# A change to a kernel

A Trainium2 kernel in raw Bass. Each change is traced through the code before it is run; then its result is given, and at the end why.

## The inputs

From the reference program:

~~~python
kernel_name = 'mk_cond_resid_d2_seqx_r4_52c477'
_drawn_inputs = setup_inputs
def setup_inputs(seed: int=0):
    np.random.seed(seed)
    _w = jnp.asarray
    def _rec_inputs():
        import jax
        import jax.numpy as jnp
        _rk = jax.random.key(seed)
        x = -0.000125 + 0.9999 * jax.random.normal(jax.random.fold_in(_rk, 1), (8, 256, 1024), jnp.float32)
        _lenS = 256 - jax.random.randint(jax.random.fold_in(_rk, 7), (8,), 0, max(1, 256 // 4) + 1, jnp.int32)
        _lenS2 = 256 - jax.random.randint(jax.random.fold_in(_rk, 8), (8,), 0, max(1, 256 // 4) + 1, jnp.int32)
        itok_B_0_7 = jax.random.randint(jax.random.fold_in(_rk, 11), (8,), 0, 8, jnp.int32)
        itok_B_0_15 = jax.random.randint(jax.random.fold_in(_rk, 12), (8,), 0, 16, jnp.int32)
        return (x, itok_B_0_7, itok_B_0_15)
    x, itok_B_0_7, itok_B_0_15 = _rec_inputs()
    def _L0_cond_setup():
        import jax, jax.numpy as jnp
        import numpy as np
        TOP_K = 2
        LANG_BIAS = 5.0
        SCALING = 32.0 / 16.0
        LANGUAGE_PAD_ID = -1
        key = jax.random.key(seed)
        ks = jax.random.split(key, 6)
        B, T, D, O, E, R = (4, 512, 1024, 1024, 8, 16)
        x = jax.random.normal(ks[0], (B, T, D), dtype=jnp.float32)
        language_ids = jax.random.randint(ks[1], (B,), 0, E).astype(jnp.int64)
        W = jax.random.normal(ks[2], (O, D), dtype=jnp.float32) * (1.0 / np.sqrt(D))
        Wr = jax.random.normal(ks[3], (E, D), dtype=jnp.float32) * (1.0 / np.sqrt(D))
        A = jax.random.normal(ks[4], (E, R, D), dtype=jnp.float32) * (1.0 / np.sqrt(D))
        Bm = jax.random.normal(ks[5], (O, R), dtype=jnp.float32) * 0.0
        Bm = jnp.broadcast_to(Bm, (E, O, R)) + jax.random.normal(ks[5], (E, O, R), dtype=jnp.float32) * 0.02
        return {'x': x, 'language_ids': language_ids, 'W': W, 'Wr': Wr, 'A': A, 'B': Bm}
    _L0_cond_all = _L0_cond_setup()
    _L0_cond_in = {k: v for k, v in _L0_cond_all.items() if k in ('W', 'Wr', 'A', 'B')}
    del _L0_cond_all
    def _L1_cond_setup():
        import jax, jax.numpy as jnp
        import numpy as np
        MAX_LORAS = 16
        IN, OUT = (1024, 1024)
        B, S = (8, 512)
        key = jax.random.key(seed)
        k1, k2, k3 = jax.random.split(key, 3)
        x = jax.random.normal(k1, (B, S, IN), dtype=jnp.float32)
        adapter_ids = jax.random.randint(k2, (B,), 0, MAX_LORAS)
        weight = jax.random.normal(k3, (MAX_LORAS, OUT, IN), dtype=jnp.float32) * 0.02
        return {'x': x, 'adapter_ids': adapter_ids, 'weight': weight}
    _L1_cond_all = _L1_cond_setup()
    _L1_cond_in = {k: v for k, v in _L1_cond_all.items() if k in ('weight',)}
    del _L1_cond_all
    return {'x': x, 'itok_B_0_7': itok_B_0_7, 'itok_B_0_15': itok_B_0_15, 'L0_cond_W': _L0_cond_in['W'], 'L0_cond_Wr': _L0_cond_in['Wr'], 'L0_cond_A': _L0_cond_in['A'], 'L0_cond_B': _L0_cond_in['B'], 'L1_cond_weight': _L1_cond_in['weight']}
def setup_inputs(seed=0):
    import zlib
    import numpy as np
    out = dict(_drawn_inputs(seed))
    spreads = {}
    factors = {'L0_cond_Wr': 4.977}
    for name, (base, spread) in spreads.items():
        noise = np.random.default_rng([zlib.crc32(name.encode()), seed]).standard_normal(out[name].shape)
        drawn = base * np.exp(spread * noise) if base else spread * noise
        out[name] = jnp.asarray(drawn.astype(out[name].dtype))
    for name, factor in factors.items():
        out[name] = (out[name] * factor).astype(out[name].dtype)
    return out
~~~

## The kernel

This version passes the check below. Parts that the changes do not touch are left out, as marked.

~~~python
import concourse.bass as bass
from concourse import mybir
from contextlib import ExitStack
def cond_resid_kernel(nc, x, lang_ids, adapter_ids, w0, wr, a, b, w1, out):
    F32 = mybir.dt.float32
    F32R = mybir.dt.float32r
    I32 = mybir.dt.int32
    U32 = mybir.dt.uint32
    ALU = mybir.AluOpType
    ACT = mybir.ActivationFunctionType
    NB, T, D = x.shape
    E, R, _ = a.shape
    NA = w1.shape[0]
    P = 128
# ... lines 15 to 17 left out
    M = D // P
    HM = M // 2
    HALF = 512
    XT = HALF // P
    TT = T // P
    SPANS = NB * T // (2 * HALF)
    ER = E * R
    FC = ER + E
    LANG_BIAS = 5.0
    SCALING = 2.0
    GATE_STEPS = 10
# ... lines 29 to 40 left out
    def x_item(s, h, t):
        return ("x", s, h, t)
    GROUPS = 3
# ... lines 44 to 49 stand in the diff
    EARLY_TURNS = 8
    LOADS = ([("a",)] + [x_item(0, 0, t) for t in range(XT)] + [("w", m) for m in range(HM)] +
             [x_item(0, 1, t) for t in range(XT)] + [("w", m) for m in range(HM, M)] + [("b",)] +
             [x_item(1, h, t) for h in range(2) for t in range(XT)])
    N_LOADS = len(LOADS)
    SLOT = {item: k % RAW for k, item in enumerate(LOADS)}
    for n in range(NW1):
        SLOT["w1", n] = (N_LOADS + n) % RAW if n < EARLY else (n - EARLY + RAW) % RAW1
    ALL_LOADS = LOADS + [("w1", n) for n in range(NW1)]
    TURN_AT = {item: k for k, item in enumerate(ALL_LOADS)}
    FILLS, BEFORE = {}, {}
    for s in range(RAW1):
        here = [item for item in ALL_LOADS if SLOT[item] == s]
        for k, item in enumerate(here):
            FILLS[item] = k + 1
            BEFORE[item] = here[k - 1] if k else None
    PIECES = [("xt", t) for t in range(XT)] + [("wt", r) for r in range(HM)]
    PIECES += [("x", 0, 6, t) for t in range(XT)] + [("u", 6, r) for r in range(HM)]
    PIECES += [("u", 7, r) for r in range(HM)] + [("x", 0, 7, k) for k in range(HM)] + [("b",), ("bd",)]
    for i in (5, 4, 3):
        PIECES += [("u", i, r) for r in range(HM)] + [("x", 0, i, k) for k in range(HM)]
    for i in ORDER:
        PIECES += [("x", 1, i, k) for k in range(HM)]
    PIECE_AT = {p: k for k, p in enumerate(PIECES)}
    RING = 8
    UNITS = []
# ... lines 76 to 81 left out
    UNIT_AT = {u: n for n, u in enumerate(UNITS)}
    x_rows = x.rearrange("n t d -> (n t) d")
    out_rows = out.rearrange("n t d -> (n t) d")
# ... lines 85 to 91 stand in the diff
            return ctx.enter_context(nc.sbuf_tensor(name, shape, dt))
        def sem(name):
            return ctx.enter_context(nc.semaphore(name))
        OP = HM * HALF
        W_SHAPE, X_SHAPE, RING_SHAPE = [P, 10 * OP], [P, M, D], [P, RING, HALF]
        with nc.sbuf_tensor("weights_f32", W_SHAPE, F32) as weights_f, \
                nc.sbuf_tensor("turned_w_f32", X_SHAPE, F32) as turned_wf, \
                nc.sbuf_tensor("tokens_f32", X_SHAPE, F32) as tokens_f, \
                nc.sbuf_tensor("ring_f32", RING_SHAPE, F32) as ring_f:
            pass
        weights, turned_w = sb("weights", W_SHAPE, F32R), sb("turned_w", X_SHAPE, F32R)
        tokens, ring = sb("tokens", X_SHAPE, F32R), sb("ring", RING_SHAPE, F32R)
        sums13 = sb("sums13", [P, HM, HALF])
        sums2 = sb("sums2", [P, HM, HALF])
# ... lines 106 to 110 left out
        stage = sb("stage", [P, 2, D])
# ... lines 112 to 118 left out
        GT = 2 * XT
# ... lines 120 to 132 left out
        def u_whole(i, low):
            at = op_at(f"{i}{'hl'[low]}")
            return weights[:, at:at + OP].rearrange("p (r f) -> p r f", r=HM)
        def quarter_w(i, r, of=turned_wf):
            return of[:, r + (HM if i in (4, 5) else 0), (HALF if i in (3, 4) else 0):][:, 0:HALF]
# ... lines 138 to 143 left out
        b_turned = weights_f[:, op_at("3h"):op_at("3h") + D]
        bd_sum = weights_f[:, op_at("3h") + D:op_at("3h") + D + HALF]
        def s2_sum(r):
            return sums2[:, r]
        t2_early = weights_f[:, op_at("4h"):op_at("4h") + OP].rearrange("p (m f) -> p m f", m=HM)
        def quarter_x(h, m, of=tokens_f):
            return of[:, h * XT:(h + 1) * XT, m * P:(m + 1) * P]
        def half_x(h, t, last):
            return tokens_f[:, h * XT + t, last * HALF:(last + 1) * HALF]
# ... lines 153 to 155 left out
        def unit(s, i, k, low, of=ring):
            return of[:, UNIT_AT[s, i, k, low] % RING].rearrange("p (t f) -> p t f", t=XT)
# ... lines 158 to 166 left out
        def sides(p):
            kind = p[0]
# ... lines 169 to 188 left out
            src = unit(s, i, k, 1, ring_f) if i == 6 else own_place(i, k, tokens_f)
            return src, x_part(s, i, k, 0), x_part(s, i, k, 1)
        def main_bank(s, r):
            return banks[:, (4 * s + r) % 8, :]
        def side_bank(s, r):
            return banks[:, (4 * s + 4 + r) % 8, :]
        def feature_bank(s, h, t):
            return (0 if s else 4) + 2 * h + t // 2
        def features_of(s, h):
            at = feature_bank(s, h, 0)
            return banks[:, at:at + 2, 0:2 * FC]
# ... lines 200 to 205 stand in the diff
        def scratch(k):
            at = GT * FC + k * GT * E
            return spare[:, at:at + GT * E].rearrange("p (j e) -> p j e", j=GT)
# ... lines 209 to 219 left out
        t1_done = sem("t1_done")
        t2_done = sem("t2_done")
        t3_done = sem("t3_done")
        t4_done = sem("t4_done")
        s1_done = sem("s1_done")
        s2_done = sem("s2_done")
        s3_done = sem("s3_done")
        s4_done = sem("s4_done")
        bd_summed = sem("bd_summed")
        hi_done = sem("hi_done")
        lo_done = sem("lo_done")
        steps = sem("steps")
        featured = sem("featured")
# ... lines 233 to 240 left out
        lora_done = sem("lora_done")
        p1_copied = sem("p1_copied")
        p1_added = sem("p1_added")
# ... lines 244 to 252 stand in the diff
        l1_ready = sem("l1_ready")
        l1_copied = sem("l1_copied")
        stored = [sem(f"stored{s}") for s in range(OUTS)]
        def quarter_at(s, quarter, r):
            return 16 * s + HM * QUARTERS.index(quarter) + r
        def added_at(s, quarter, r):
            return 12 * s + HM * ADDED.index(quarter) + r
        def featured_at(s, h, t):
            return GT * s + XT * h + t
        def w1_part(g, low):
            if g % GROUPS == 2:
                return turned_w[:, HM * low:HM * (low + 1)].rearrange("p s (m f) -> p (s m) f", m=2)
            at = 4 * OP * (g % GROUPS) + 2 * OP * low
# ... lines 266 to 269 left out
        TURN_SLOT = [n % 2 if n < EARLY_TURNS else (n - EARLY_TURNS + 2) % W1_TURNS for n in range(NW1)]
        TURN_BEFORE = [max((k for k in range(n) if TURN_SLOT[k] == TURN_SLOT[n]), default=None) for n in range(NW1)]
# ... lines 272 to 280 stand in the diff
        def l1_bank(o):
            return banks[:, (o + 4) % 8, :]
        block = ctx.enter_context(nc.Block())
        @block.sync
        def _(sp):
# ... lines 286 to 290 left out
            def load(item):
                if BEFORE[item]:
                    sp.wait_ge(transposed, TURN_AT[BEFORE[item]] + 1)
                if item[0] == "b":
                    for c in range(Q):
                        sp.dma_start(raw_tile(SLOT[item])[c * S:(c + 1) * S, :].rearrange("p (e f) -> p e f", e=E // Q),
                                     b_pairs[c]).then_inc(raw_loaded[SLOT[item]], 16)
                elif item[0] == "a":
                    fill(item, a_rows[:, :].rearrange("(q s) d -> s q d", s=S))
                elif item[0] == "x":
                    t0 = item[1] * 2 * HALF + item[2] * HALF + item[3] * P
                    fill(item, x_rows[t0:t0 + P, :].rearrange("(q s) d -> s q d", s=S))
                else:
                    fill(item, w0.rearrange("(q m s) d -> m s q d", m=M, s=S)[item[1]])
            def load_w1(n):
                item = ("w1", n)
                if BEFORE[item]:
                    sp.wait_ge(transposed, TURN_AT[BEFORE[item]] + 1)
# ... lines 309 to 355 stand in the diff
            nc.gpsimd.memset(wr_raw, 0.0).then_inc(wr_zeroed, 1)
            nc.gpsimd.memset(ident[:], 0.0).then_inc(consts, 1)
# ... lines 358 to 362 left out
            def add_ones(item):
                m = item[1] % M
                spot = raw_tile(SLOT[item]).rearrange("p (q j) -> p q j", q=Q)[:, :, m * S:(m + 1) * S]
# ... lines 366 to 418 stand in the diff
        def _(dve):
            def turn(item):
                src = raw_tile(SLOT[item])
                if item[0] == "w":
                    dve.wait_ge(ones_added, item[1] + 1)
                    dst = turned_wf[:, item[1]]
                else:
                    dve.wait_ge(raw_loaded[SLOT[item]], FILLS[item] * (Q * 16))
                if item[0] == "b":
                    dve.wait_ge(steps, product_end(0, 2))
                    nc.vector.transpose(b_turned.rearrange("p (m q k) -> p k q m", m=M, q=Q),
                                        src.rearrange("p (e k r) -> p k e r", e=E // Q, r=R)).then_inc(transposed, 1)
                    return
                if item[0] == "a":
                    nc.vector.transpose(fac[:, :, 0:ER].rearrange("p m (q s) -> p q m s", q=Q),
                                        src.rearrange("p (q m j) -> p q m j", q=Q, m=M)).then_inc(transposed, 1)
                    return
                if item[0] == "x":
                    if item[1] == 1:
                        dve.wait_ge(steps, product_end(0, 3 if item[2] else 4))
                    dst = tokens_f[:, item[2] * XT + item[3]]
                nc.vector.transpose(dst.rearrange("p (m q s) -> p q m s", m=M, q=Q),
                                    src.rearrange("p (q m j) -> p q m j", q=Q, m=M)).then_inc(transposed, 1)
            def low(p):
                dve.wait_ge(hi_done, PIECE_AT[p] + 1)
                if p[0] == "u" and p[1] == 4:
                    dve.wait_ge(s1_done, p[2] + 1)
                if p[0] == "u" and p[1] == 7:
                    dve.wait_ge(s2_done, p[2] + 1)
                if p[0] == "x" and p[2] == 3:
                    dve.wait_ge(t3_done, (p[1] + 1) * XT)
                _, high_part, low_part = sides(p)
                nc.vector.tensor_tensor(low_part, sides(p)[0], high_part.bitcast(F32), ALU.subtract).then_inc(lo_done, 1)
# ... lines 452 to 457 stand in the diff
                    dst, b22, t1 = t2_early[:, :, k * P:(k + 1) * P], half_x(1, k, 1), half_x(0, k, 0)
                    b22, t1 = (v.rearrange("p (m f) -> p m f", m=HM) for v in (b22, t1))
                else:
                    dve.wait_ge(t1_done, 2 * XT)
# ... lines 462 to 471 stand in the diff
                a11, a21 = quarter_w(7, r), quarter_w(5, r)
                nc.vector.tensor_tensor(a11, a11, a21, ALU.subtract).then_inc(s3_done, 1)
            def make_s2(r):
                dve.wait_ge(s3_done, r + 1)
                nc.vector.tensor_tensor(s2_sum(r), quarter_w(4, r), quarter_w(7, r), ALU.subtract).then_inc(s2_done, 1)
            def make_gates(s):
                at = lambda step: s * GATE_STEPS + step
                dve.wait_ge(h_copied, 2 * s + 2)
                nc.vector.tensor_tensor(
# ... lines 481 to 483 left out
                    ALU.add).then_inc(gate_steps, 1)
# ... lines 485 to 518 left out
            def gT_low(s):
                dve.wait_ge(gT_hi_done, s + 1)
                nc.vector.tensor_tensor(gT_lo[:], gT_ps(s), gT_hi[:].bitcast(F32), ALU.subtract).then_inc(gT_done, 1)
            def add_p1(s, r):
                dve.wait_ge(steps, product_end(s, 2, r))
                dve.wait_ge(p1_copied, HM * s + r + 1)
                nc.vector.tensor_tensor(sums13[:, r], side_bank(s, r), sums13[:, r], ALU.add).then_inc(p1_added, 1)
            def add_up(s, quarter, r):
                dve.wait_ge(lora_done, quarter_at(s, quarter, r) + 1)
                if quarter == "11":
                    dve.wait_ge(p1_added, HM * s + r + 1)
                elif quarter == "22":
# ... lines 531 to 544 stand in the diff
                if TURN_BEFORE[n] is not None:
# ... lines 546 to 548 left out
                nc.vector.transpose(w1_turn(n).rearrange("p (m q s) -> p q m s", m=M, q=Q),
                                    raw_tile(SLOT[item]).rearrange("p (q m j) -> p q m j", q=Q, m=M))\
                    .then_inc(transposed, 1)
            def low_w1(n):
                dve.wait_ge(w1_hi_done, n + 1)
                nc.vector.tensor_tensor(w1_dest(n, 1), w1_turn(n).rearrange("p (m f) -> p m f", m=M),
                                        w1_dest(n, 0).bitcast(F32), ALU.subtract).then_inc(w1_ready, 1)
# ... lines 556 to 567 left out
            nc.vector.tensor_tensor(bias[:], iota_f[:].unsqueeze(1).to_broadcast([P, NB, E]),
                                    lang_f[:].unsqueeze(2).to_broadcast([P, NB, E]), ALU.is_equal).then_inc(setup, 1)
# ... lines 570 to 576 left out
            turn(("w", 1))
            low(("wt", 0))
            turn(("w", 2))
            low(("wt", 1))
            turn(("w", 3))
# ... lines 582 to 595 stand in the diff
            make_s3(0)
            make_s2(0)
            turn(("w", 5))
# ... lines 599 to 606 left out
            turn(("w", 7))
# ... lines 608 to 628 stand in the diff
                    low_w1(0)
# ... lines 630 to 708 stand in the diff
            make_gates(1)
            low(("x", 1, 7, 1))
            low(("x", 1, 7, 2))
# ... lines 712 to 729 stand in the diff
            act.wait_ge(wr_zeroed, 1)
# ... lines 731 to 734 left out
            def high(p):
                kind = p[0]
                if kind == "xt":
                    act.wait_ge(transposed, TURN_AT[x_item(0, 0, p[1])] + 1)
                elif kind == "wt":
                    act.wait_ge(transposed, TURN_AT["w", p[1]] + 1)
# ... lines 741 to 761 left out
                else:
# ... lines 763 to 771 left out
                    else:
                        act.wait_ge(transposed, TURN_AT[x_item(s, 1 if i == 3 else 0, XT - 1)] + 1)
                    if UNIT_AT[s, i, k, 0] >= RING:
                        last = UNITS[UNIT_AT[s, i, k, 0] - RING]
                        act.wait_ge(steps, k_end(*last[0:3]))
                    if i in (1, 2):
                        last = UNITS[UNIT_AT[s, i, k, 1] - RING]
                        act.wait_ge(steps, k_end(*last[0:3]))
                nc.scalar.activation(sides(p)[1], sides(p)[0], ACT.Copy).then_inc(hi_done, 1)
            def highs(kind, *which):
                for r in range(HM):
                    high((kind, *which, r))
# ... lines 784 to 791 stand in the diff
                act.wait_ge(drop_ready, s + 1)
                nc.scalar.activation(second[:], drop[:], ACT.Exp).then_inc(second_ready, 1)
            def gT_high(s):
                act.wait_ge(gT_turned, s + 1)
                if s:
                    act.wait_ge(lora_done, 16)
                nc.scalar.activation(gT_hi[:], gT_ps(s), ACT.Copy).then_inc(gT_hi_done, 1)
# ... lines 799 to 829 stand in the diff
                elif row == 1:
# ... lines 831 to 842 stand in the diff
                if g < GROUPS:
                    act.wait_ge(steps, product_end(1, (2, 4, 3)[g]))
                else:
                    act.wait_ge(l1_ready, (g - GROUPS + 1) * TT)
                nc.scalar.activation(w1_dest(n, 0), w1_turn(n).rearrange("p (m f) -> p m f", m=M), ACT.Copy)\
                    .then_inc(w1_hi_done, 1)
            def put_out(o):
                row, half, t = o // (2 * TT), o // TT % 2, o % TT
# ... lines 851 to 857 stand in the diff
                                     l1_bank(o).rearrange("p (k q s) -> p q k s", q=Q, k=HM),
                                     ACT.Copy).then_inc(l1_copied, 1)
                act.wait_ge(l1_copied, o + 1)
                dst = out_rows[row * T + t * P:row * T + (t + 1) * P, :]\
                    .rearrange("p (q h f) -> h p q f", q=Q, h=2)[half]
                act.dma_start(dst, sums13[:, s].rearrange("p (q f) -> p q f", q=Q)).then_inc(stored[s], 16)
# ... lines 864 to 875 left out
            high(("x", 0, 6, 2))
            copy_p1(0, 3)
            high(("x", 0, 6, 3))
            copy_h(0, 1)
# ... lines 880 to 945 stand in the diff
            high(("x", 1, 7, 0))
            exponentials(1)
            high(("x", 1, 7, 1))
            high(("x", 1, 7, 2))
            high(("x", 1, 7, 3))
            for r in range(HM):
                copy_u2(1, r)
# ... lines 953 to 971 stand in the diff
        def _(pe):
# ... lines 973 to 975 left out
            def features(s, h):
                if s == 0 and h == 0:
# ... lines 978 to 984 stand in the diff
                    for m in range(M):
                        mm = nc.tensor.matmul(ps, xT[:, m, :], fac[:, m, 0:FC], start=m == 0, stop=m == M - 1)
                    mm.then_inc(featured, 1)
# ... lines 988 to 1033 left out
            def span(s):
# ... lines 1035 to 1049 left out
                product(s, 3, lambda r: pe.wait_ge(summed_up, added_at(s, "22", r) + 1), False, side_bank)
                pe.wait_ge(lo_done, PIECE_AT["bd",] + 1)
# ... lines 1052 to 1059 left out
            features(1, 1)
            product(1, 1, lambda r: pe.wait_ge(summed_up, added_at(0, "12", r) + 1), True, main_bank)
# ... lines 1062 to 1075 stand in the diff
                            pe.wait_ge(l1_copied, o - 7)
                        tok = slice(t * P, (t + 1) * P)
                        for m in range(M):
                            x_hi, x_lo = x1_part(row, 0)[:, m, tok], x1_part(row, 1)[:, m, tok]
# ... lines 1080 to 1104 left out
~~~

## The check

Each version is built for the chip and then run in the instruction-level simulator with its race detector on. The run must end, and the outputs must be finite and agree with the reference within bounds. A version can fail by a data race, a semaphore race, a deadlock, NaN or inf, wrong values, a read of memory that it has not written, or a refusal by the build. The simulator fills memory that was never written with NaN and refuses most reads of bytes that still belong to an earlier tile.

## Change 1, to the kernel above

~~~diff
--- before.py
+++ after.py
@@ -44,6 +44,7 @@
     NW1 = NB * M
     L1_OUTS = NB * 2 * TT
     OUTS = 4
+    KEPT = 4
     RAW = 3
     RAW1 = 5
     EARLY = 9
@@ -85,7 +86,7 @@
     a_rows = a.rearrange("e r d -> (e r) d")
     w1_rows = w1.rearrange("n o i -> (n o) i")
     b_pairs = b.rearrange("(c e) (s k) r -> c s e (k r)", c=Q, s=S)
-    x1_kept = nc.dram_tensor("x1_kept", [M, P, 2, NB * T], F32, kind="Internal").ap()
+    x1_kept = nc.dram_tensor("x1_kept", [NB, P, M, T], F32, kind="Internal").ap()
     ctx = ExitStack()
     with ctx:
         def sb(name, shape, dt=F32):
@@ -200,6 +201,8 @@
         def gT_ps(s):
             at = 0 if s else 4
             return banks[:, at:at + 2, :]
+        def kept_slot(e):
+            return stage[:].rearrange("p a (b f) -> p (a b) f", b=2)[:, e % KEPT]
         wr_raw = sums2[:, 0, 0:2 * P]
         spare = stage[:].rearrange("p s f -> p (s f)")
         h_all = spare[:, 0:GT * FC].rearrange("p (j f) -> p j f", j=GT)
@@ -244,9 +247,10 @@
         u2_copied = sem("u2_copied")
         u3_copied = sem("u3_copied")
         summed_up = sem("summed_up")
+        c21_copied = sem("c21_copied")
+        kept = [sem(f"kept{s}") for s in range(KEPT)]
         x1_hi_done = sem("x1_hi_done")
-        x1_lo_done = sem("x1_lo_done")
-        kept = [sem(f"kept{s}") for s in range(2)]
+        x1_ready = sem("x1_ready")
         x1_loaded = [sem(f"x1_loaded{s}") for s in range(2)]
         w1_hi_done = sem("w1_hi_done")
         w1_ready = sem("w1_ready")
@@ -272,9 +276,11 @@
         def w1_turn(n):
             at = 8 * OP + TURN_SLOT[n] * D
             return weights_f[:, at:at + D]
+        def x1_place(row, low, of=tokens):
+            at = (row % 2) * XT + (0 if low else 2)
+            return of[:, at:at + 2]
         def x1_part(row, low):
-            at = (row % 2) * XT + 2 * low
-            return tokens[:, at:at + 2].rearrange("p s (m f) -> p (s m) f", m=HM)
+            return x1_place(row, low).rearrange("p s (m f) -> p (s m) f", m=HM)
         def raw_tile(slot):
             return raw[:, slot] if slot < RAW else ring_f[:, 2 * (slot - RAW):2 * (slot - RAW) + 2]\
                 .rearrange("p s f -> p (s f)")
@@ -309,47 +315,11 @@
                 else:
                     sp.wait_ge(steps, product_end(1, 3))
                 fill(item, w1_rows[bass.ds(ids[n // M] * D, D), :].rearrange("(q m s) d -> m s q d", m=M, s=S)[n % M])
-            def keep(s, quarter, r):
-                e = quarter_at(s, quarter, r)
-                m = r + (HM if quarter[0] == "2" else 0)
-                t0 = s * 2 * HALF + (HALF if quarter[1] == "2" else 0)
-                sp.wait_ge(x1_lo_done, e + 1)
-                sp.dma_start(x1_kept[m, :, :, t0:t0 + HALF], stage[:, e % 2].rearrange("p (h f) -> p h f", h=2))\
-                    .then_inc(kept[e % 2], 16)
-            def keep_all(s, quarter):
-                for r in range(HM):
-                    keep(s, quarter, r)
-            for item in LOADS[:LOADS.index(x_item(1, 0, RAW))]:
+            for item in LOADS:
                 load(item)
             sp.wait_ge(adapters_loaded, 16)
             ids = [sp.value_load(adapters[0:1, r:r + 1], min_val=0, max_val=NA - 1) for r in range(NB)]
-            keep_all(0, "11")
-            keep_all(0, "22")
-            load(x_item(1, 0, 3))
-            load(x_item(1, 1, 0))
-            load(x_item(1, 1, 1))
-            load(x_item(1, 1, 2))
-            keep_all(0, "21")
-            load(x_item(1, 1, 3))
-            keep_all(0, "12")
-            for n in range(5):
-                load_w1(n)
-            keep_all(1, "11")
-            load_w1(5)
-            load_w1(6)
-            load_w1(7)
-            keep_all(1, "22")
-            load_w1(8)
-            keep_all(1, "21")
-            load_w1(9)
-            load_w1(10)
-            keep(1, "12", 0)
-            keep(1, "12", 1)
-            load_w1(11)
-            keep(1, "12", 2)
-            load_w1(12)
-            keep(1, "12", 3)
-            for n in range(13, NW1):
+            for n in range(NW1):
                 load_w1(n)
         @block.gpsimd
         def _(pool):
@@ -366,53 +336,10 @@
                 pool.wait_ge(raw_loaded[SLOT[item]], FILLS[item] * (Q * 16))
                 nc.gpsimd.tensor_tensor(spot, spot, ident[:].rearrange("p (q j) -> p q j", q=Q), ALU.add)\
                     .then_inc(ones_added, 1)
-            def make_t1(s, t):
-                pool.wait_ge(transposed, TURN_AT[x_item(s, 1, t)] + 1)
-                pool.wait_ge(featured, featured_at(s, 0, t) + 1)
-                pool.wait_ge(lo_done, PIECE_AT[("x", 1, 1, HM - 1) if s else ("xt", t)] + 1)
-                nc.gpsimd.tensor_tensor(half_x(0, t, 0), half_x(1, t, 0), half_x(0, t, 0), ALU.subtract)\
-                    .then_inc(t1_done, 1)
-            def make_t3(s, t):
-                pool.wait_ge(featured, featured_at(s, 1, t) + 1)
-                nc.gpsimd.tensor_tensor(half_x(1, t, 0), half_x(1, t, 1), half_x(1, t, 0), ALU.subtract)\
-                    .then_inc(t3_done, 1)
-            def make_s4(r):
-                pool.wait_ge(s2_done, r + 1)
-                a12 = quarter_w(3, r)
-                nc.gpsimd.tensor_tensor(a12, a12, s2_sum(r), ALU.subtract).then_inc(s4_done, 1)
-            def make_t4(t):
-                pool.wait_ge(t2_done, t + 1)
-                b21 = half_x(0, t, 1).rearrange("p (m f) -> p m f", m=HM)
-                nc.gpsimd.tensor_tensor(b21, b21, t2_early[:, :, t * P:(t + 1) * P], ALU.subtract)\
-                    .then_inc(t4_done, 1)
-            def sum_bd():
-                pool.wait_ge(transposed, TURN_AT["b",] + 1)
-                nc.gpsimd.tensor_tensor(bd_sum, b_turned[:, 0:HALF], b_turned[:, HALF:D], ALU.subtract)\
-                    .then_inc(bd_summed, 1)
-            def make_s1(r):
-                pool.wait_ge(s3_done, r + 1)
-                a21, a22 = quarter_w(5, r), quarter_w(4, r)
-                nc.gpsimd.tensor_tensor(a21, a21, a22, ALU.add).then_inc(s1_done, 1)
             for m in range(HM):
                 add_ones(("w", m))
-            for t in range(XT):
-                make_t1(0, t)
             for r in range(HM):
                 add_ones(("w", HM + r))
-            pool.wait_ge(s2_done, HM)
-            for t in range(XT):
-                make_t3(0, t)
-            for r in range(HM):
-                make_s4(r)
-            sum_bd()
-            for r in range(HM):
-                make_s1(r)
-            for t in range(XT):
-                make_t4(t)
-            for t in range(XT):
-                make_t1(1, t)
-            for t in range(XT):
-                make_t3(1, t)
             for n in range(NW1):
                 add_ones(("w1", n))
         @block.vector
@@ -452,6 +379,12 @@
             def lows(kind, *which):
                 for r in range(HM):
                     low((kind, *which, r))
+            def make_t1(s, t):
+                dve.wait_ge(transposed, TURN_AT[x_item(s, 1, t)] + 1)
+                dve.wait_ge(featured, featured_at(s, 0, t) + 1)
+                dve.wait_ge(lo_done, PIECE_AT[("x", 1, 1, HM - 1) if s else ("xt", t)] + 1)
+                nc.vector.tensor_tensor(half_x(0, t, 0), half_x(1, t, 0), half_x(0, t, 0), ALU.subtract)\
+                    .then_inc(t1_done, 1)
             def make_t2(s, k):
                 if s == 0:
                     dve.wait_ge(t1_done, k + 1)
@@ -462,10 +395,31 @@
                     dve.wait_ge(steps, k_end(*UNITS[UNIT_AT[1, 6, k, 1] - RING][0:3]))
                     dst, b22, t1 = unit(1, 6, k, 1, ring_f), quarter_x(1, HM + k), quarter_x(0, k)
                 nc.vector.tensor_tensor(dst, b22, t1, ALU.subtract).then_inc(t2_done, 1)
-            def make_t4(k):
-                dve.wait_ge(t2_done, HM + k + 1)
-                b21 = quarter_x(0, HM + k)
-                nc.vector.tensor_tensor(b21, b21, unit(1, 6, k, 1, ring_f), ALU.subtract).then_inc(t4_done, 1)
+            def make_t3(s, t):
+                dve.wait_ge(featured, featured_at(s, 1, t) + 1)
+                dve.wait_ge(t1_done, s * XT + t + 1)
+                nc.vector.tensor_tensor(half_x(1, t, 0), half_x(1, t, 1), half_x(1, t, 0), ALU.subtract)\
+                    .then_inc(t3_done, 1)
+            def make_t4(s, k):
+                dve.wait_ge(t2_done, s * HM + k + 1)
+                if s == 0:
+                    b21 = half_x(0, k, 1).rearrange("p (m f) -> p m f", m=HM)
+                    t2 = t2_early[:, :, k * P:(k + 1) * P]
+                else:
+                    b21, t2 = quarter_x(0, HM + k), unit(1, 6, k, 1, ring_f)
+                nc.vector.tensor_tensor(b21, b21, t2, ALU.subtract).then_inc(t4_done, 1)
+            def sum_bd():
+                nc.vector.tensor_tensor(bd_sum, b_turned[:, 0:HALF], b_turned[:, HALF:D], ALU.subtract)\
+                    .then_inc(bd_summed, 1)
+            def make_s1(r):
+                dve.wait_ge(s3_done, r + 1)
+                dve.wait_ge(s2_done, r + 1)
+                a21, a22 = quarter_w(5, r), quarter_w(4, r)
+                nc.vector.tensor_tensor(a21, a21, a22, ALU.add).then_inc(s1_done, 1)
+            def make_s4(r):
+                dve.wait_ge(s2_done, r + 1)
+                a12 = quarter_w(3, r)
+                nc.vector.tensor_tensor(a12, a12, s2_sum(r), ALU.subtract).then_inc(s4_done, 1)
             def make_s3(r):
                 dve.wait_ge(transposed, TURN_AT["w", HM + r] + 1)
                 dve.wait_ge(lo_done, PIECE_AT["wt", r] + 1)
@@ -531,14 +485,16 @@
                     dve.wait_ge(u3_copied, HM * s + r + 1)
                 else:
                     dve.wait_ge(u2_copied, HM * s + r + 1)
+                e = quarter_at(s, quarter, r)
+                if e >= KEPT:
+                    dve.wait_ge(kept[e % KEPT], e // KEPT * 16)
                 part = (sums2 if quarter == "12" else sums13)[:, r]
-                nc.vector.tensor_tensor(part, side_bank(s, r), part, ALU.add).then_inc(summed_up, 1)
-            def x1_low(s, quarter, r):
-                e = quarter_at(s, quarter, r)
-                src = main_bank(s, r) if quarter == "21" else (sums2 if quarter == "12" else sums13)[:, r]
-                dve.wait_ge(x1_hi_done, e + 1)
-                nc.vector.tensor_tensor(stage[:, e % 2, HALF:D].bitcast(F32R), src, stage[:, e % 2, 0:HALF],
-                                        ALU.subtract).then_inc(x1_lo_done, 1)
+                nc.vector.tensor_tensor(kept_slot(e), side_bank(s, r), part, ALU.add).then_inc(summed_up, 1)
+            def x1_low(row):
+                for j in range(2):
+                    dve.wait_ge(x1_hi_done, 2 * row + j + 1)
+                    nc.vector.tensor_tensor(x1_place(row, 1)[:, j], x1_place(row, 1, tokens_f)[:, j],
+                                            x1_place(row, 0)[:, j].bitcast(F32), ALU.subtract).then_inc(x1_ready, 1)
             def turn_w1(n):
                 item = ("w1", n)
                 dve.wait_ge(ones_added, M + n + 1)
@@ -582,14 +538,18 @@
             low(("wt", 2))
             turn(x_item(0, 1, 0))
             low(("wt", 3))
+            make_t1(0, 0)
             turn(x_item(0, 1, 1))
             make_t2(0, 0)
+            make_t1(0, 1)
             turn(x_item(0, 1, 2))
             low(("x", 0, 6, 0))
             make_t2(0, 1)
+            make_t1(0, 2)
             turn(x_item(0, 1, 3))
             low(("x", 0, 6, 1))
             make_t2(0, 2)
+            make_t1(0, 3)
             turn(("w", 4))
             low(("x", 0, 6, 2))
             make_t2(0, 3)
@@ -608,21 +568,36 @@
             make_s3(3)
             make_s2(3)
             low(("u", 6, 2))
-            low(("u", 6, 3))
+            for t in range(XT):
+                make_t3(0, t)
+                if t == 0:
+                    low(("u", 6, 3))
             lows("u", 7)
-            turn(("b",))
+            for r in range(HM):
+                make_s4(r)
             lows("x", 0, 7)
-            low(("b",))
-            for r in range(HM):
-                add_p1(0, r)
             dve.wait_ge(setup, 4)
             make_gates(0)
+            add_p1(0, 0)
+            add_p1(0, 1)
+            turn(("b",))
+            make_s1(0)
+            low(("b",))
+            add_p1(0, 2)
+            add_p1(0, 3)
+            make_s1(1)
+            make_s1(2)
             gT_low(0)
-            low(("bd",))
+            make_s1(3)
             def span(s):
                 if s == 0:
                     lows("u", 5)
-                lows("x", s, 5)
+                low(("x", s, 5, 0))
+                for r in range(HM):
+                    add_up(s, "11", r)
+                low(("x", s, 5, 1))
+                low(("x", s, 5, 2))
+                low(("x", s, 5, 3))
                 if s:
                     turn_w1(0)
                     turn_w1(1)
@@ -630,79 +605,54 @@
                     turn_w1(2)
                     low_w1(1)
                     turn_w1(3)
-                for r in range(HM):
-                    add_up(s, "11", r)
-                x1_low(s, "11", 0)
-                x1_low(s, "11", 1)
-                if s == 0:
+                else:
+                    sum_bd()
+                    for t in range(XT):
+                        make_t4(0, t)
+                    low(("bd",))
                     lows("u", 4)
-                else:
+                lows("x", s, 4)
+                if s:
                     low_w1(2)
                     turn_w1(4)
-                low(("x", s, 4, 0))
-                low(("x", s, 4, 1))
-                x1_low(s, "11", 2)
-                x1_low(s, "11", 3)
-                low(("x", s, 4, 2))
-                low(("x", s, 4, 3))
-                if s:
                     low_w1(3)
                     turn_w1(5)
                 for r in range(HM):
                     add_up(s, "22", r)
-                x1_low(s, "22", 0)
-                x1_low(s, "22", 1)
                 if s == 0:
                     lows("u", 3)
-                low(("x", s, 3, 0))
-                low(("x", s, 3, 1))
-                x1_low(s, "22", 2)
-                x1_low(s, "22", 3)
-                low(("x", s, 3, 2))
-                low(("x", s, 3, 3))
-                if s:
+                lows("x", s, 3)
+                if s == 0:
+                    for t in range(XT):
+                        turn(x_item(1, 0, t))
+                else:
                     low_w1(4)
                     turn_w1(6)
                     low_w1(5)
                     turn_w1(7)
-                x1_low(s, "21", 0)
-                x1_low(s, "21", 1)
-                if s == 0:
-                    for t in range(XT):
-                        turn(x_item(1, 0, t))
-                else:
                     low_w1(6)
                     low_w1(7)
-                x1_low(s, "21", 2)
-                x1_low(s, "21", 3)
             span(0)
             low(("x", 1, 1, 0))
             low(("x", 1, 1, 1))
             turn(x_item(1, 1, 0))
             for r in range(HM):
                 add_up(0, "12", r)
-            turn(x_item(1, 1, 1))
-            x1_low(0, "12", 0)
-            x1_low(0, "12", 1)
-            turn(x_item(1, 1, 2))
+            for t in range(1, XT):
+                turn(x_item(1, 1, t))
             low(("x", 1, 1, 2))
             low(("x", 1, 1, 3))
-            turn(x_item(1, 1, 3))
-            x1_low(0, "12", 2)
-            x1_low(0, "12", 3)
             lows("x", 1, 2)
-            make_t2(1, 0)
-            make_t4(0)
-            make_t2(1, 1)
-            make_t4(1)
-            low(("x", 1, 6, 0))
-            make_t2(1, 2)
-            make_t4(2)
-            low(("x", 1, 6, 1))
-            low(("x", 1, 6, 2))
-            make_t2(1, 3)
-            make_t4(3)
+            for t in range(XT):
+                make_t1(1, t)
+            for k in range(HM):
+                make_t2(1, k)
+                make_t4(1, k)
+                if k:
+                    low(("x", 1, 6, k - 1))
             low(("x", 1, 6, 3))
+            for t in range(XT):
+                make_t3(1, t)
             for r in range(HM):
                 add_p1(1, r)
             low(("x", 1, 7, 0))
@@ -712,18 +662,17 @@
             low(("x", 1, 7, 3))
             gT_low(1)
             span(1)
+            x1_low(0)
             for r in range(HM):
                 add_up(1, "12", r)
-            x1_low(1, "12", 0)
-            x1_low(1, "12", 1)
             turn_w1(8)
             turn_w1(9)
             low_w1(8)
-            x1_low(1, "12", 2)
-            x1_low(1, "12", 3)
             for n in range(10, NW1):
                 turn_w1(n)
                 low_w1(n - 1)
+                if n % M == M // 2 and n // M < NB:
+                    x1_low(n // M)
             low_w1(NW1 - 1)
         @block.scalar
         def _(act):
@@ -784,8 +733,8 @@
             def copy_h(s, h):
                 act.wait_ge(featured, featured_at(s, h, XT - 1) + 1)
                 if s:
-                    for slot in range(2):
-                        act.wait_ge(kept[slot], 8 * 16)
+                    for slot in range(KEPT):
+                        act.wait_ge(kept[slot], HM * 16)
                 nc.scalar.activation(h_all[:, h * XT:(h + 1) * XT, :].rearrange("p (k i) f -> p k (i f)", i=2),
                                      features_of(s, h), ACT.Copy).then_inc(h_copied, 1)
             def exponentials(s):
@@ -799,31 +748,38 @@
             def copy_p1(s, r):
                 act.wait_ge(steps, product_end(s, 1, r))
                 if s:
-                    act.wait_ge(x1_lo_done, quarter_at(0, "22", r) + 1)
+                    act.wait_ge(summed_up, added_at(0, "22", r) + 1)
                 nc.scalar.activation(sums13[:, r], main_bank(s, r), ACT.Copy).then_inc(p1_copied, 1)
             def copy_u2(s, r):
                 act.wait_ge(steps, product_end(s, 6, r))
                 if s:
-                    act.wait_ge(x1_lo_done, quarter_at(0, "12", r) + 1)
+                    act.wait_ge(summed_up, added_at(0, "12", r) + 1)
                 else:
                     act.wait_ge(s4_done, r + 1)
                     act.wait_ge(lo_done, PIECE_AT["u", 6, r] + 1)
                 nc.scalar.activation(sums2[:, r], main_bank(s, r), ACT.Copy).then_inc(u2_copied, 1)
             def copy_u3(s, r):
                 act.wait_ge(steps, product_end(s, 7, r))
-                act.wait_ge(x1_lo_done, quarter_at(s, "11", r) + 1)
+                act.wait_ge(summed_up, added_at(s, "11", r) + 1)
                 nc.scalar.activation(sums13[:, r], main_bank(s, r), ACT.Copy).then_inc(u3_copied, 1)
-            def x1_high(s, quarter, r):
+            def keep(s, quarter, r):
                 e = quarter_at(s, quarter, r)
+                m = r + (HM if quarter[0] == "2" else 0)
+                row = s * (NB // 2) + (HALF // T if quarter[1] == "2" else 0)
                 if quarter == "21":
-                    act.wait_ge(lora_done, e + 1)
-                    src = main_bank(s, r)
+                    act.wait_ge(c21_copied, HM * s + r + 1)
                 else:
                     act.wait_ge(summed_up, added_at(s, quarter, r) + 1)
-                    src = (sums2 if quarter == "12" else sums13)[:, r]
-                if e >= 2:
-                    act.wait_ge(kept[e % 2], e // 2 * 16)
-                nc.scalar.activation(stage[:, e % 2, 0:HALF].bitcast(F32R), src, ACT.Copy).then_inc(x1_hi_done, 1)
+                act.dma_start(x1_kept[row:row + HALF // T, :, m, :].rearrange("n p t -> p n t"),
+                              kept_slot(e).rearrange("p (n t) -> p n t", t=T)).then_inc(kept[e % KEPT], 16)
+            def keep_all(s, quarter):
+                for r in range(HM):
+                    keep(s, quarter, r)
+            def copy_c21(s, r):
+                e = quarter_at(s, "21", r)
+                act.wait_ge(lora_done, e + 1)
+                act.wait_ge(kept[e % KEPT], e // KEPT * 16)
+                nc.scalar.activation(kept_slot(e), main_bank(s, r), ACT.Copy).then_inc(c21_copied, 1)
             def load_x1(row):
                 if row == 0:
                     act.wait_ge(steps, product_end(1, 4))
@@ -831,12 +787,15 @@
                     act.wait_ge(steps, product_end(1, 3))
                 else:
                     act.wait_ge(l1_ready, (row - 1) * 2 * TT)
-                for slot in range(2):
-                    act.wait_ge(kept[slot], (8 if row < NB // 2 else 16) * 16)
-                for low in range(2):
-                    act.dma_start(x1_part(row, low).bitcast(F32),
-                                  x1_kept[:, :, low, row * T:(row + 1) * T].rearrange("m p t -> p m t"))\
-                        .then_inc(x1_loaded[row % 2], 16)
+                for slot in range(KEPT):
+                    act.wait_ge(kept[slot], (HM if row < NB // 2 else 2 * HM) * 16)
+                act.dma_start(x1_place(row, 1, tokens_f).rearrange("p s f -> p (s f)"),
+                              x1_kept[row].rearrange("p m t -> p (m t)")).then_inc(x1_loaded[row % 2], 16)
+            def x1_high(row):
+                act.wait_ge(x1_loaded[row % 2], (row // 2 + 1) * 16)
+                for j in range(2):
+                    nc.scalar.activation(x1_place(row, 0)[:, j], x1_place(row, 1, tokens_f)[:, j],
+                                         ACT.Copy).then_inc(x1_hi_done, 1)
             def high_w1(n):
                 g = n // HM
                 act.wait_ge(transposed, TURN_AT["w1", n] + 1)
@@ -851,7 +810,7 @@
                 s = o % OUTS
                 act.wait_ge(l1_ready, o + 1)
                 if o < OUTS:
-                    act.wait_ge(x1_lo_done, quarter_at(1, "22", HM - 1) + 1)
+                    act.wait_ge(summed_up, added_at(1, "22", HM - 1) + 1)
                 else:
                     act.wait_ge(stored[s], o // OUTS * 16)
                 nc.scalar.activation(sums13[:, s].rearrange("p (q k s) -> p q k s", q=Q, k=HM),
@@ -880,66 +839,46 @@
             highs("u", 6)
             highs("u", 7)
             highs("x", 0, 7)
-            high(("b",))
+            exponentials(0)
             for r in range(HM):
                 copy_u2(0, r)
-            exponentials(0)
+            high(("b",))
             gT_high(0)
-            high(("bd",))
             def span(s):
                 if s == 0:
                     highs("u", 5)
                 highs("x", s, 5)
+                for r in range(HM):
+                    copy_u3(s, r)
+                keep_all(s, "11")
                 if s:
-                    for n in range(3):
+                    for n in range(4):
                         high_w1(n)
-                x1_high(s, "11", 0)
-                x1_high(s, "11", 1)
-                if s == 0:
+                else:
+                    high(("bd",))
                     highs("u", 4)
-                else:
-                    high_w1(3)
-                high(("x", s, 4, 0))
-                high(("x", s, 4, 1))
-                x1_high(s, "11", 2)
-                x1_high(s, "11", 3)
-                high(("x", s, 4, 2))
-                high(("x", s, 4, 3))
-                for r in range(HM):
-                    copy_u3(s, r)
-                x1_high(s, "22", 0)
-                x1_high(s, "22", 1)
+                highs("x", s, 4)
+                keep_all(s, "22")
                 if s == 0:
                     highs("u", 3)
-                high(("x", s, 3, 0))
-                high(("x", s, 3, 1))
-                x1_high(s, "22", 2)
-                x1_high(s, "22", 3)
-                high(("x", s, 3, 2))
-                high(("x", s, 3, 3))
+                highs("x", s, 3)
                 if s:
+                    load_x1(0)
                     high_w1(4)
-                    load_x1(0)
                     high_w1(5)
-                x1_high(s, "21", 0)
-                x1_high(s, "21", 1)
+                for r in range(HM):
+                    copy_c21(s, r)
+                keep_all(s, "21")
                 if s:
                     high_w1(6)
                     high_w1(7)
-                x1_high(s, "21", 2)
-                x1_high(s, "21", 3)
+                    x1_high(0)
             span(0)
-            high(("x", 1, 1, 0))
-            high(("x", 1, 1, 1))
-            x1_high(0, "12", 0)
-            x1_high(0, "12", 1)
-            high(("x", 1, 1, 2))
-            high(("x", 1, 1, 3))
-            x1_high(0, "12", 2)
-            x1_high(0, "12", 3)
+            highs("x", 1, 1)
+            keep_all(0, "12")
+            highs("x", 1, 2)
             copy_h(1, 0)
             copy_h(1, 1)
-            highs("x", 1, 2)
             for r in range(HM):
                 copy_p1(1, r)
             highs("x", 1, 6)
@@ -953,19 +892,19 @@
             gT_high(1)
             span(1)
             load_x1(1)
-            x1_high(1, "12", 0)
-            x1_high(1, "12", 1)
+            keep_all(1, "12")
             high_w1(8)
             high_w1(9)
-            x1_high(1, "12", 2)
-            x1_high(1, "12", 3)
             for o in range(L1_OUTS):
                 for n in range(M + 2 + 2 * o, M + 2 + 2 * o + 2):
                     if n < NW1:
                         high_w1(n)
                 put_out(o)
-                if o % (2 * TT) == 2 * TT - 1 and o // (2 * TT) + 2 < NB:
-                    load_x1(o // (2 * TT) + 2)
+                row, last = o // (2 * TT), o % (2 * TT)
+                if last == 1 and row + 1 < NB:
+                    x1_high(row + 1)
+                if last == 2 * TT - 1 and row + 2 < NB:
+                    load_x1(row + 2)
             for s in range(OUTS):
                 act.wait_ge(stored[s], L1_OUTS // OUTS * 16)
         @block.tensor
@@ -978,7 +917,7 @@
                     pe.wait_ge(fac_done, 1)
                 for t in range(XT):
                     if s and t % 2 == 0:
-                        pe.wait_ge(x1_lo_done, quarter_at(0, "21", 2 * h + t // 2) + 1)
+                        pe.wait_ge(c21_copied, 2 * h + t // 2 + 1)
                     pe.wait_ge(transposed, TURN_AT[x_item(s, h, t)] + 1)
                     xT = tokens_f[:, h * XT + t].rearrange("p (m f) -> p m f", m=M)
                     ps = banks[:, feature_bank(s, h, t), (t % 2) * FC:(t % 2 + 1) * FC]
@@ -1062,14 +1001,14 @@
             product(1, 2, lambda r: pe.wait_ge(h_copied, 3 + r // 2), True, side_bank)
             span(1)
             for row in range(NB):
-                pe.wait_ge(x1_loaded[row % 2], (row // 2 + 1) * 2 * 16)
+                pe.wait_ge(x1_ready, 2 * (row + 1))
                 for j in range(2):
                     g = 2 * row + j
                     pe.wait_ge(w1_ready, (g + 1) * HM)
                     for t in range(TT):
                         o = g * TT + t
                         if o < HM:
-                            pe.wait_ge(x1_lo_done, quarter_at(1, "21", o) + 1)
+                            pe.wait_ge(c21_copied, HM + o + 1)
                         elif o < 2 * HM:
                             pe.wait_ge(summed_up, added_at(1, "12", o - HM) + 1)
                         else:
~~~

### Trace

1. The hunks in order.
- Constants: `KEPT = 4`. `x1_kept` becomes `[NB, P, M, T]` F32.
- `kept_slot(e)`: four 512-wide slots in `stage`, which `spare` also names.
- Semaphores: `c21_copied`, four `kept`, `x1_ready`; `x1_lo_done` goes.
- `x1_place` and `x1_part`: raw/low at token slots 0-1 (+4 for odd rows), high at 2-3 (+4).
- SP: the keeps leave, so loads run straight through.
- Pool: T1, T3, S4, bd, S1 and T4 move to the vector queue.
- Vector: those makers are added, `add_up` writes `kept_slot(e)`, `x1_low(row)` is per row, and the order is recast.
- Scalar: `keep`, `copy_c21`, `load_x1`, `x1_high(row)`, and a new order in the final loop.
- PE: waits on `c21_copied` and `x1_ready`.

2. Sizes. T = 256 and D = 1024, so M = 8, HM = 4, TT = 2, XT = 4, NB = 8, `L1_OUTS` = 32, NW1 = 64. `stage` is [P, 2, 1024], which cut with b = 2 gives [P, 4, 512]; `kept_slot(e)` is [P, 512], and "p (n t)" with t = 256 gives n = 2. The DRAM side `x1_kept[row:row+2, :, m, :]` becomes p, 2, 256, so the shapes match. The row base for s = 1, quarter "22" is 4 + 2 = 6, covering rows 6 and 7. No new SBUF tensor appears.

3. Can a kept slot be overwritten while its DMA still reads it? By `quarter_at`, a span has 16 entries. `added_at` skips one quarter, while `quarter_at` places "21" at 8..11 and "12" at 12..15. `add_up` waits `kept[e % KEPT], e // KEPT * 16`: e = 4 needs 16, e = 12 needs 48, e = 16 needs 64. `copy_c21` at e = 8 needs 32. Each slot has one DMA in flight, and each wait is for the full count. The Trainium skill's page on DMA says only the full 16 means the data landed, and that two DMAs in flight sharing one semaphore break this; neither problem arises here.

4. Does the `spare` use of `stage` collide? Span 0's first `add_up` waits `lora_done`, which follows the transposed gates, so the gate scratch has been consumed. Span 1's `copy_h` waits each `kept[slot]` for HM*16 = 64, which is four DMAs per slot, all of span 0. Those DMAs are issued by the `keep_all` calls for span 0, the last of them `keep_all(0, "12")`, earlier on the same queue. Closed.

5. Who writes x1 before its reads? `load_x1(0)` waits `product_end(1, 4)` and kept counts of 64, then fills token slots 0-1 as 2048 contiguous F32. `x1_high` waits `x1_loaded` at 16 and writes slots 2-3 through `tokens` (F32R). `x1_low` waits `x1_hi_done`, subtracts in place and increments `x1_ready` twice. PE waits `2 * (row + 1)`. The (m, t) order of the load agrees with `x1_part`'s (s m) f view. The data path is ordered.

6. Moved makers: T1 still waits transposed, featured and lo_done. T3 gains `t1_done`. S1 waits `s3_done` and `s2_done`, and S4 waits `s2_done`. `sum_bd` has lost its wait on `transposed`. Is the turn of "b" ordered before it? `low(("b",))` precedes it and waits `hi_done` for "b", whose high copy reads what that turn wrote; its own wait is in left-out lines. T4 for span 0 waits `t2_done` at k + 1, as on Pool. No clear fault in these.

7. Does the early queue order progress? Vector at `add_up(0, "11", r)` needs `lora_done` and, for r = 0..3, no kept count. Scalar does `highs("x", 0, 5)`, `copy_u3`, `keep_all`. `copy_u3` needs `summed_up` of "11", which Vector issues after `low(("x", s, 5, 0))`; its high copy is already ahead on Scalar. For `add_up(0, "12", r)` the count of 48 comes from `keep_all(0, "21")`, issued at the end of Scalar's span. That progresses.

8. Row 0: Scalar's span 1 ends in `x1_high(0)`. Vector's `x1_low(0)` stands after `span(1)` and before `add_up(1, "12")`. Scalar's `keep_all(1, "12")` comes after `x1_high(0)`, so no circle forms here.

9. The final loops need the same test: can Vector's `x1_low` wait on Scalar work that sits behind a turn Vector has yet to issue? Vector's loop: `for n in range(10, NW1)`: `turn_w1(n)`, `low_w1(n - 1)`, and `if n % M == M // 2 and n // M < NB: x1_low(n // M)`.
- n = 10: turn 10, low 9.
- n = 11: turn 11, low 10.
- n = 12: 12 % 8 = 4, so turn 12, low 11, then `x1_low(1)`, which waits `x1_hi_done` ≥ 3.
- n = 13: turn 13 stands behind that wait.

10. Scalar's loop over o issues `high_w1` for n in `range(M + 2 + 2 * o, M + 2 + 2 * o + 2)`.
- o = 0: high 10, high 11, `put_out(0)`; last = 0, so no `x1_high`.
- o = 1: high 12, high 13, `put_out(1)`; then last = 1 calls `x1_high(1)`.
`x1_high(0)` supplied only 2 counts of `x1_hi_done`, so counts 3 and 4 come from `x1_high(1)`, behind `high_w1(13)`.

11. `high_w1(13)` begins with `act.wait_ge(transposed, TURN_AT["w1", n] + 1)`. LOADS holds 1 + 4 + 4 + 4 + 4 + 1 + 8 = 26 items, so the wait is for 26 + 13 + 1 = 40. Up to and including turn 12, Vector has issued 26 + 13 = 39 turns, one increment each. The fortieth is `turn_w1(13)`, behind `x1_low(1)`. Could another engine supply it? Every printed increment of `transposed` is on a Vector transpose.

12. The circle: Vector holds in `x1_low(1)` for `x1_hi_done` = 3; Scalar holds in `high_w1(13)` for `transposed` = 40. Neither queue passes its wait, since the Trainium skill's page on PSUM calls the ScalarE and VectorE queues strict FIFO. PE runs out of `x1_ready` for row 1, and cannot release either queue. Left-out lines inside `turn_w1` could only add waits.

13. Weighing: the kept slots, the DRAM layout and the moved makers hold on the printed lines. The circle at w1 piece 13 depends only on fixed loop indices and is met on every schedule. No earlier certain fault was found, so the run should stop with Vector and Scalar waiting on each other just after the second layer begins.

Verdict before the run: it deadlocks (chance of passing: 3 in 100).

### Result

The version deadlocked.

~~~text
DeadlockException: Deadlock detected!
simulate(): machine quiescent with 60 timeline(s) still parked — deadlock:
  core 0 I-155: parked on SemWait { wait: SyncWait { sync_type: semaphore, id: 111, ant_name: Some("transposed"), wait_mode: sem_ge_imm, wait_value: Some(19), wait_reg: None }, receive_overhead_ns: 0 }
  core 0 I-1639: parked on SemWait { wait: SyncWait { sync_type: semaphore, id: 102, ant_name: Some("raw_loaded2"), wait_mode: sem_ge_imm, wait_value: Some(576), wait_reg: None }, receive_overhead_ns: 35 }
  core 0 I-2027: parked on SemWait { wait: SyncWait { sync_type: semaphore, id: 123, ant_name: Some("hi_done"), wait_mode: sem_ge_imm, wait_value: Some(34), wait_reg: None }, receive_overhead_ns: 7 }
[cut]
~~~

## Trying a fix

The message, which is cut, parks I-2027 on `hi_done` 34; only `low` prints such a wait. `PIECES` gives `("x", 0, 5, 3)` place 33: 24 pieces through x 7, then b, bd, four u 5 and x 5. The change moved `high(("bd",))` behind `highs("x", s, 5)`, leaving 33 increments. Scalar next reaches bd, whose left-out wait is likely `bd_summed`; Vector's `sum_bd` stands behind `low(("x", s, 5, 3))`. The separate waits for `transposed` 19 and `raw_loaded2` 576 fit stalled loads. Both queues take bd after x 5, so `PIECES` must follow; this also corrects `lo_done` counts. The circle of steps 9 to 12 is real and later: `x1_low(R)` must follow turn 8R + 5, so its slot moves by one.

~~~diff
--- before.py
+++ after.py
@@ -67,7 +67,9 @@
     PIECES = [("xt", t) for t in range(XT)] + [("wt", r) for r in range(HM)]
     PIECES += [("x", 0, 6, t) for t in range(XT)] + [("u", 6, r) for r in range(HM)]
-    PIECES += [("u", 7, r) for r in range(HM)] + [("x", 0, 7, k) for k in range(HM)] + [("b",), ("bd",)]
+    PIECES += [("u", 7, r) for r in range(HM)] + [("x", 0, 7, k) for k in range(HM)] + [("b",)]
     for i in (5, 4, 3):
         PIECES += [("u", i, r) for r in range(HM)] + [("x", 0, i, k) for k in range(HM)]
+        if i == 5:
+            PIECES += [("bd",)]
     for i in ORDER:
         PIECES += [("x", 1, i, k) for k in range(HM)]
@@ -672,5 +674,5 @@
                 turn_w1(n)
                 low_w1(n - 1)
-                if n % M == M // 2 and n // M < NB:
+                if n % M == M // 2 + 1 and n // M < NB:
                     x1_low(n // M)
             low_w1(NW1 - 1)
~~~

The piece x 5, 3 now waits for 33, which Scalar supplies before bd. Vector then reaches `sum_bd`, and PE's printed bd wait stands after product 3. In the last loops, turn 8R + 5 precedes `x1_low(R)`, while `high_w1(8R + 5)` and the earlier output need nothing behind it. The last such n is 61, below 64. The main risk is a left-out wait or an aliasing race in code that the deadlock kept from running. Chance of passing: 75 in 100.

The patched version passed the check.

The run confirms that the patched version ends with agreeing values; it was not run on a chip. The patch cures the mismatch and keeps the change's order, apart from `x1_low`, which it places one turn later. The hunk that moves `x1_low` was not tested alone, so its need is not proven by a run. "`x1_low(R)` must follow turn 8R + 5" is too strong: `x1_high` could instead precede `high_w1(8R + 5)`. "Scalar next reaches bd" skips `copy_u3` and `keep_all`. The `bd_summed` wait is a guess at left-out lines.

## Why change 1 failed

`low(p)` waits `hi_done` for `PIECE_AT[p] + 1`, so PIECES must match Scalar's issue order. Before the change it did: Scalar copied "bd" ahead of the "u", 5 pieces, and Pool made the sum, so `sum_bd` did not stand behind Vector's subtractions for the "x", 0, 5 pieces. A second rule covers the w1 circle: Vector may wait for a Scalar result only after the turns that Scalar takes before it. The first cycle closes only if the copy of "bd" waits for `bd_summed`, a wait that would be in left-out lines. With that wait it follows from the queue programs, so a chip would hang too; not run there.

The trace in hindsight. The verdict was right. The cause named was not the one met: steps 9 to 12 describe a later circle at w1 piece 13. It is sound by the code but was never reached in a failing run. The patched version removes it with `n % M == M // 2 + 1`.

Step 6, "No clear fault in these": false, `sum_bd` stands behind a `low` that lacks one count.
Step 7, "That progresses": false, Vector stops at ("x", 0, 5, 3), before Scalar reaches `keep_all(0, "21")`.
Step 13, "just after the second layer begins": false, it stops in span 0. Its "the moved makers hold on the printed lines" is false for the reason given under step 6, and its "is met on every schedule" is false because the failing version never reaches w1 piece 13.

Step 3's quarter order rests on the left-out QUARTERS. Step 6 left the wait of the "b" copy to hidden lines.

To carry over. When a change moves a copy whose completion is counted by its place in a list such as PIECES, recount the list index against the new issue order on both the incrementing and the waiting queue, for every piece between the old and new positions.
